# A change to a kernel

A Trainium2 kernel in raw Bass. Each change is traced through the code before it is run; then its result is given, and at the end why.

## The inputs

From the reference program:

~~~python
kernel_name = 'mk_decoder_preln_d2_seqx_r8_105e98'
~~~

The reference program's inputs, by name, type and shape:

~~~text
x: float32 [16, 128, 256]
ctx_1024: float32 [16, 128, 128]
mask_BxS2_bf1: bool [16, 128]
L0_attn_Wqkv: float32 [768, 256]
L0_attn_Wout: float32 [256, 256]
L0_xattn_Wq: float32 [256, 2048]
L0_xattn_Wk: float32 [128, 2048]
L0_xattn_Wv: float32 [128, 2048]
L0_xattn_Wo: float32 [2048, 256]
L0_xattn_gq: float32 [128]
L0_xattn_gk: float32 [128]
L0_ffn_router_weight: float32 [8, 256]
L0_ffn_sh_gate: float32 [1024, 256]
L0_ffn_sh_up: float32 [1024, 256]
L0_ffn_sh_down: float32 [256, 1024]
L0_ffn_r_gate: float32 [128, 256]
L0_ffn_r_up: float32 [128, 256]
L0_ffn_r_down: float32 [256, 128]
L1_attn_Wq: float32 [256, 256]
L1_attn_bq: float32 [256]
L1_attn_Wk: float32 [256, 64]
L1_attn_bk: float32 [64]
L1_attn_Wv: float32 [256, 64]
L1_attn_bv: float32 [64]
L1_attn_Wo: float32 [256, 256]
L1_attn_bo: float32 [256]
L1_xattn_Wq: float32 [256, 2048]
L1_xattn_Wk: float32 [128, 1024]
L1_xattn_Wv: float32 [128, 1024]
L1_xattn_Wo: float32 [2048, 256]
L1_ffn_gate_w: float32 [1024, 256]
L1_ffn_up_w: float32 [1024, 256]
L1_ffn_down_w: float32 [256, 1024]
~~~

## The kernel

This version passes the check below. Parts that the changes do not touch are left out, as marked.

~~~python
import numpy as np
import concourse.bass as bass
from concourse import mybir
from contextlib import ExitStack
F32 = mybir.dt.float32
BF16 = mybir.dt.bfloat16
F32R = mybir.dt.float32r
I32 = mybir.dt.int32
HIGH_BITS = -(1 << 12)
ALU = mybir.AluOpType
ACT = mybir.ActivationFunctionType
AX = mybir.AxisListType
P = 128
BATCHES = 16
PARTS = ((0, 0), (0, 1), (1, 0))
EMBED = 256
EC = EMBED // P
LN_EPS = 1e-5
NEG = -1e30
def nonneg(count):
    return max(count, 0) if isinstance(count, int) else count
class Chain:
    def __init__(self, engine, sem, per):
        self.engine, self.sem, self.per = engine, sem, per
    def start(self, batch):
        self.base, self.done = batch * self.per, 0
    def __call__(self, instruction):
        self.done += 1
        assert self.done <= self.per
        instruction.then_inc(self.sem, 1)
        self.engine.wait_ge(self.sem, self.base + self.done)
def pipeline(engine, step):
    step(0, 0, True, False, False)
    step(1, 1, True, True, False)
    step(2, 0, True, True, True)
    step(3, 1, True, True, True)
    with engine.Fori(4, BATCHES - 1, 2) as t:
        step(t, 0, True, True, True)
        step(t + 1, 1, True, True, True)
    step(BATCHES, 0, False, True, True)
    step(BATCHES + 1, 1, False, False, True)
SEMAPHORES = 50
class Core:
    def __init__(self, nc, ctx):
        self.nc, self.ctx = nc, ctx
        self.x = ctx.enter_context(nc.sbuf_tensor("x", [P, BATCHES * EMBED], F32))
        self.mean = ctx.enter_context(nc.sbuf_tensor("mean", [P, BATCHES], F32))
        self.variance = ctx.enter_context(nc.sbuf_tensor("variance", [P, BATCHES], F32))
        self.rstd = ctx.enter_context(nc.sbuf_tensor("rstd", [P, BATCHES], F32))
        self.minus_half = ctx.enter_context(nc.sbuf_tensor("minus_half", [P, BATCHES], F32))
        self.ident = ctx.enter_context(nc.sbuf_tensor("ident", [P, P], F32))
        self.ident_bf = ctx.enter_context(nc.sbuf_tensor("ident_bf", [P, P], BF16))
# ... lines 53 to 60 stand in the diff
        self.x_loaded = [ctx.enter_context(nc.semaphore(f"x_loaded_{c}")) for c in range(4)]
        self.weights_loaded = [ctx.enter_context(nc.semaphore(f"weights_loaded_{n}")) for n in range(6)]
    def batch_x(self, b):
        return self.x[:, bass.ds(b * EMBED, EMBED)]
    def column(self, tensor, b):
        return tensor[:, bass.ds(b, 1)]
class Layer:
    def __init__(self, core, n, name, ctx):
        self.parity, self.used = n % 2, 0
        self.core, self.nc, self.name, self.ctx = core, core.nc, name, ctx
        self.h = self.sbuf("h", [P, EMBED], F32)
        self.hT = self.sbuf("hT", [P, EC, P], F32)
        self.new_x = self.sbuf("new_x", [P, EMBED], F32)
        self.stats = self.sbuf("stats", [P, 6], F32)
        self.mean_var = self.sbuf("mean_var", [P, 2], F32)
        self.h_ready = self.sem("h_ready")
        self.hT_filled = self.sem("hT_filled")
        self.hT_ready = self.sem("hT_ready")
        self.y_filled = self.sem("y_filled")
        self.x_updated = self.sem("x_updated")
        self.tail_chain = self.sem("tail_chain")
    def sbuf(self, name, shape, dtype=F32):
        return self.ctx.enter_context(self.nc.sbuf_tensor(f"{self.name}_{name}", shape, dtype))
    def sem(self, name):
        self.used += 1
        return self.core.semaphores[self.parity][self.used - 1]
    def clear_last_layers_semaphores(self, sp):
        last = [s.num for s in self.core.semaphores[1 - self.parity]]
        assert last == list(range(last[0], last[0] + SEMAPHORES))
        sp.sem_clear(range(last[0], last[0] + SEMAPHORES))
    def pool_rstd(self, pool, b, steps):
        pool.wait_ge(self.tail_chain, steps * (b + 1))
        pool.tensor_tensor(self.core.column(self.core.rstd, b), self.core.column(self.core.variance, b),
                           self.core.minus_half[:, 0:1], ALU.pow)
    def dve_normalise(self, dve, b):
        dve.wait_ge(self.hT_filled, nonneg(b))
        dve.tensor_scalar(self.h[:, :], self.core.batch_x(b), self.core.column(self.core.mean, b),
                          self.core.column(self.core.rstd, b), ALU.subtract, ALU.mult)\
           .then_inc(self.h_ready, 1)
    def pe_transpose_h(self, pe, b, bank):
        pe.wait_ge(self.h_ready, b + 1)
        for c in range(EC):
            last = pe.transpose(bank[:, c * P:(c + 1) * P], self.h[:, c * P:(c + 1) * P],
                                self.core.ident[:, :])
        last.then_inc(self.hT_filled, 1)
    def act_copy_hT(self, act, b, bank):
        act.wait_ge(self.hT_filled, b + 1)
        act.activation(self.hT[:, :, :], bank[:, 0:EMBED].rearrange("p (c t) -> p c t", c=EC),
                       ACT.Copy).then_inc(self.hT_ready, 1)
    def dve_update_x(self, dve, b, y, chain, scale=None):
        dve.wait_ge(self.y_filled, b + 1)
# ... lines 112 to 116 left out
        update.then_inc(self.x_updated, 1)
        dve.wait_ge(self.x_updated, b + 1)
        self.dve_statistics(dve, b, chain)
    def dve_statistics(self, dve, b, chain):
        chain(dve.bn_stats(self.stats[:, :], self.new_x[:, :]))
        dve.tensor_scalar(self.core.batch_x(b), self.new_x[:, :], 1.0, None, ALU.mult)
        chain(dve.bn_aggr(self.mean_var[:, :], self.stats[:, :]))
        dve.tensor_scalar(self.core.column(self.core.mean, b), self.mean_var[:, 0:1], 1.0, None, ALU.mult)
        chain(dve.tensor_scalar(self.core.column(self.core.variance, b), self.mean_var[:, 1:2], LN_EPS,
                                None, ALU.add))
STATISTICS_STEPS = 3
def setup(nc, core, x_dram, ident_dram, weights):
    with ExitStack() as ctx:
        layer = Layer(core, 1, "setup", ctx)
# ... lines 131 to 134 left out
        PER = BATCHES // CHUNKS
# ... lines 136 to 140 left out
        def _(sp):
            for c in range(CHUNKS):
# ... lines 143 to 145 left out
                if c == 0:
                    sp.dma_start(core.ident[:, :], ident_dram).then_inc(ident_loaded, 16)
# ... lines 148 to 176 left out
def load_weights(sp, core, n, dram, parts=2):
# ... lines 178 to 183 left out
WEIGHT_PARTS = 2
SPLIT_COLUMNS = 6144
def batch_there(b):
    return not isinstance(b, int) or 0 <= b < BATCHES
def causal_attention(nc, core, dram, weights, next_weights, high_weights, low_weights):
    HEADS, D = 16, 16
    SLOTS = 4
    PER = HEADS // SLOTS
    SCALE = float(D) ** -0.5
    ROWS = 32
    TILE = 32
    HALF = D // 2
    n = 0
    with ExitStack() as ctx:
        layer = Layer(core, n, "causal", ctx)
        sem, sbuf = layer.sem, layer.sbuf
        region = core.region[n]
        at = 0
        def place(columns, pattern=None, **sizes):
            nonlocal at
            part = region[:, at:at + columns]
# ... lines 205 to 216 left out
        hT = [layer.hT, place(EC * P, "p (c t) -> p c t", c=EC)]
# ... lines 218 to 225 left out
        reciprocal = sbuf("reciprocal", [P, HEADS])
# ... lines 227 to 232 left out
        bank_h, bank_qk, bank_qkT = core.banks[5:8]
# ... lines 234 to 243 left out
        weights_high, weights_low, weights_split = sem("weights_high"), sem("weights_low"), sem("weights_split")
# ... lines 245 to 296 left out
            def step(t, s):
                if batch_there(t):
                    mask_maxima(t, s, 1)
                if batch_there(t + 1):
                    narrow_own_keys(t + 1, 1 - s)
                if batch_there(t):
                    split_weights(t, s)
                if batch_there(t + 1):
                    mask_maxima(t + 1, 1 - s, 0)
                if batch_there(t - 2):
                    layer.pool_rstd(pool, t - 2, STATISTICS_STEPS)
# ... lines 308 to 406 left out
            def update_x(b):
                dve.wait_ge(layer.y_filled, b + 1)
                dve.tensor_tensor(layer.new_x[:, :], core.batch_x(b), bank_qk[:, 0:EMBED], ALU.add)\
                   .then_inc(layer.x_updated, 1)
# ... lines 411 to 563 left out
        self.largest, self.scale, self.inverse = (layer.sbuf(f"{name}_{x}", [P, blocks])
                                                  for x in ("largest", "scale", "inverse"))
# ... lines 566 to 601 left out
def normed_cross_attention(nc, core, dram, next_weights, high_weights, low_weights):
    HEADS, D = 16, P
    GROUPS = 4
    PER = HEADS // GROUPS
# ... lines 606 to 608 left out
        layer = Layer(core, n, "cross1", ctx)
        sem, sbuf = layer.sem, layer.sbuf
        region = core.region[n % 2]
# ... lines 612 to 618 left out
        high = [sbuf(f"high{s}", [P, EC + 1, P], F32R) for s in range(2)]
        low = [sbuf(f"low{s}", [P, EC + 1, P], F32R) for s in range(2)]
        split_weights = (high_weights, low_weights)
# ... lines 622 to 624 left out
        maxima, shift, sums, reciprocal = small("maxima"), small("shift"), small("sums"), small("reciprocal")
# ... lines 626 to 628 left out
        bank_q, bank_k, bank_qT, bank_kT, bank_scores, bank_probsT, bank_out, bank_y = core.banks
# ... lines 630 to 632 left out
        high_ready, halves_ready = sem("high_ready"), sem("halves_ready")
# ... lines 634 to 688 left out
            def step(t, s):
                for g in range(GROUPS):
                    i = GROUPS * t + g
                    if there(i + 1):
                        rms_of_k(i + 1, (g + 1) % 2)
                    if there(i):
                        divide(i, g % 2)
                    if there(i + 1):
                        rms_of_q(i + 1, (g + 1) % 2)
                    if g == 2 and batch_there(t - 1):
                        layer.pool_rstd(pool, t - 1, STATISTICS_STEPS)
# ... lines 700 to 804 left out
            def update_x(b):
                dve.wait_ge(added, GROUPS * (b + 1))
                dve.tensor_tensor(layer.new_x[:, :], core.batch_x(b), bank_y[:, 0:EMBED], ALU.add)\
                   .then_inc(layer.x_updated, 1)
# ... lines 809 to 853 left out
            def turn_h(b, s):
                pe.wait_ge(layer.h_ready, b + 1)
                pe.wait_ge(context_loaded[s], loads(b, s))
                pe.wait_ge(kT_ready, nonneg(GROUPS * (b - 1) + 2))
                turn(bank_kT, [layer.h[:, 0:P], layer.h[:, P:2 * P], context[s][:, :]], layer.hT_filled)
# ... lines 859 to 938 left out
def masked_cross_attention(nc, core, dram, next_weights):
    HEADS, D = 16, P
# ... lines 941 to 943 left out
    PER = HEADS // GROUPS
    SCALE = float(D) ** -0.5
# ... lines 946 to 948 left out
    with ExitStack() as ctx:
        layer = Layer(core, n, "cross4", ctx)
        sem, sbuf = layer.sem, layer.sbuf
        region = core.region[n % 2]
        at = 0
        def weight(columns, pattern, **sizes):
            nonlocal at
            part = region[:, at:at + columns]
            at += columns
            return part.rearrange(pattern, **sizes)
# ... lines 959 to 968 left out
        hT = [layer.hT, sbuf("hT1", [P, EC, P])]
# ... lines 970 to 974 left out
        maxima, shift, sums, reciprocal = small("maxima"), small("shift"), small("sums"), small("reciprocal")
# ... lines 976 to 981 left out
        bank_q, bank_h, bank_scores = core.banks[0], core.banks[1], core.banks[2:4]
        bank_probsT, bank_out, bank_y = core.banks[4], core.banks[5], core.banks[6:8]
# ... lines 984 to 1032 left out
            def step(t, s):
                for g in range(GROUPS):
                    i = GROUPS * t + g
                    if there(i):
                        divide(i, g % 2)
                    if g == 0 and batch_there(t - 1):
                        round_slice(t - 1, 1 - s)
                    if g == 3 and batch_there(t - 1):
                        layer.pool_rstd(pool, t - 1, STATISTICS_STEPS)
            batches_in_turn(pool, step)
        @block.scalar
        def _(act):
# ... lines 1045 to 1058 left out
            def exponentials(i, x):
                act.wait_ge(shift_ready, i + 1)
                act.wait_ge(probsT_filled, nonneg(i - 1))
                for j in range(PER):
                    last = act.activation(probs[x][:, j, :], bank_scores[x][:, j * P:(j + 1) * P], ACT.Exp,
                                          scale=SCALE, bias=shift[x][:, j:j + 1])
# ... lines 1065 to 1088 left out
        def _(dve):
# ... lines 1090 to 1097 left out
            tail_step = Chain(dve, layer.tail_chain, STATISTICS_STEPS)
# ... lines 1099 to 1124 left out
            def update_x(b, s):
                dve.wait_ge(added, GROUPS * (b + 1))
                dve.tensor_tensor(layer.new_x[:, :], core.batch_x(b), bank_y[s][:, 0:EMBED], ALU.add)\
                   .then_inc(layer.x_updated, 1)
# ... lines 1129 to 1148 left out
        def _(pe):
            pe.wait_ge(core.weights_loaded[n], 16 * WEIGHT_PARTS)
            def fuse(k):
                if k >= 8:
                    pe.wait_ge(fused_ready[k % 2], (k - 8) // 2 + 1)
                bank = core.banks[k % 8]
# ... lines 1155 to 1174 left out
            def turn_h(b, s):
                pe.wait_ge(layer.h_ready, b + 1)
                pe.wait_ge(keys_loaded[s], loads(b, s))
                pe.wait_ge(layer.hT_ready, nonneg(b))
                turn(bank_h, [layer.h[:, 0:P], layer.h[:, P:2 * P], keys[s][:, :]], layer.hT_filled)
            def project_q(i, b, s, g):
                if g == 0:
                    pe.wait_ge(layer.hT_ready, b + 1)
# ... lines 1183 to 1209 left out
            def add_output(i, x, b, s, g):
                pe.wait_ge(headsT_ready, i + 1)
                if g == 0:
                    pe.wait_ge(layer.x_updated, nonneg(b - 1))
                for j in range(PER):
                    h = g * PER + j
                    last = pe.matmul(bank_y[s][:, 0:EMBED], headsT[x][:, j, :], wo[:, h, :],
                                     start=(h == 0), stop=(h == HEADS - 1))
                last.then_inc(added, 1)
            def step(t, s):
                for g in range(GROUPS):
# ... lines 1221 to 1228 left out
                    if g == 1 and batch_there(t + 1):
                        turn_h(t + 1, 1 - s)
                    if there(i + 1):
                        project_q(i + 1, b1, s1, g1)
                    if there(i - 1):
                        turn_probs(i - 1, g0 % 2)
                    if there(i - 2):
                        add_output(i - 2, g2 % 2, b2, s2, g2)
                    if there(i - 1):
                        weigh_context(i - 1, g0 % 2, b0, s0, g0)
# ... lines 1239 to 1394 stand in the diff
    GROUPS = 8
    PER = HEADS // GROUPS
    ROWS = PER * D
    SLOTS = P // ROWS
    SCALE = float(D) ** -0.5
    VW = 2 * D
    TILE = 2 * VW
    with ExitStack() as ctx:
        layer = Layer(core, n, "grouped", ctx)
        sem, sbuf = layer.sem, layer.sbuf
        region = core.region[n % 2]
        wq, wk, wo = (region[:, k * EC * EMBED:(k + 1) * EC * EMBED].rearrange("p (c n) -> p c n", c=EC)
                      for k in range(3))
        wv = region[:, 3 * EC * EMBED:3 * EC * EMBED + EC * GROUPS * D].rearrange("p (c n) -> p c n", c=EC)
# ... lines 1409 to 1422 left out
        reciprocal = sbuf("reciprocal", [P, HEADS])
# ... lines 1424 to 1436 left out
        def values_of(s, first, width):
            tiles = values[s].rearrange("p (i x) -> p i x", i=EC)[:, :, 0:P]
# ... lines 1439 to 1476 left out
            def step(t, s):
                if batch_there(t + 1):
                    narrow_q(t + 1, 1 - s)
                if batch_there(t - 2):
                    layer.pool_rstd(pool, t - 2, STATISTICS_STEPS)
                if batch_there(t + 2):
                    narrow_own_keys(t + 2, s)
# ... lines 1484 to 1557 left out
        def _(dve):
            heads_step = Chain(dve, heads_chain, 1)
            tail_step = Chain(dve, layer.tail_chain, STATISTICS_STEPS)
# ... lines 1561 to 1586 left out
            def update_x(b):
                dve.wait_ge(layer.y_filled, b + 1)
                dve.tensor_tensor(layer.new_x[:, :], core.batch_x(b), bank_misc[:, 0:EMBED], ALU.add)\
                   .then_inc(layer.x_updated, 1)
# ... lines 1591 to 1651 left out
            def project(wt):
                for m in range(EC):
                    for c in range(EC):
                        last = pe.matmul(bank_misc[:, m * P:(m + 1) * P], wt[:, c, m * P:(m + 1) * P],
                                         layer.hT[:, c, :], start=(c == 0), stop=(c == EC - 1))
                return last
# ... lines 1658 to 1675 left out
            def turn_h(b):
                pe.wait_ge(layer.h_ready, b + 1)
                for c in range(EC):
                    last = pe.transpose(bank_misc[:, c * P:(c + 1) * P], layer.h[:, c * P:(c + 1) * P],
                                        core.ident[:, :])
                last.then_inc(layer.hT_filled, 1)
# ... lines 1682 to 1732 left out
def mx_mlp(nc, core, dram, out):
    n = 5
    INTER = 1024
    TILES = INTER // P
    HALVES = INTER // 512
    GATE_UP_JOBS, WEIGHT_JOBS = 2 * EC * INTER // 512, 3 * EC * INTER // 512
    with ExitStack() as ctx:
        layer = Layer(core, n, "mx", ctx)
        sem, sbuf = layer.sem, layer.sbuf
        raw = core.region[n % 2]
        turned = core.region[1 - n % 2]
        w_gate = turned[:, 0:EC * INTER].rearrange("p (c n) -> p c n", c=EC)
        w_up = turned[:, EC * INTER:2 * EC * INTER].rearrange("p (c n) -> p c n", c=EC)
        w_down = turned[:, 2 * EC * INTER:3 * EC * INTER].rearrange("p (i n) -> p i n", i=TILES)
# ... lines 1747 to 1749 left out
        tanh = [sbuf(f"tanh{j}", [P, 512]) for j in range(HALVES)]
        gated = [sbuf(f"gated{j}", [P, 512]) for j in range(HALVES)]
        inner = [sbuf(f"inner{s}", [P, INTER]) for s in range(2)]
# ... lines 1753 to 1755 left out
        bank_h, bank_turn, bank_y = core.banks[0], core.banks[5:7], core.banks[7]
        bank_gate, bank_up = [core.banks[1], core.banks[3]], [core.banks[2], core.banks[4]]
# ... lines 1758 to 1761 left out
        half_filled, tanh_ready = sem("half_filled"), sem("tanh_ready")
        gated_ready, inner_ready = sem("gated_ready"), sem("inner_ready")
# ... lines 1764 to 1769 left out
            def step(t, s, front, middle, tail):
                if tail:
                    b = t - 2
                    sp.wait_ge(result_ready, b + 1)
                    sp.dma_start(out[bass.ds(b, 1), :, :].rearrange("b p e -> (b p) e"), result[s][:, :])\
                      .then_inc(stored[s], 16)
# ... lines 1776 to 1826 left out
        def _(dve):
            inner_step = Chain(dve, scale_chain, 5 * HALVES)
            h_step = Chain(dve, h_chain, 5)
            def step(t, s, front, middle, tail):
# ... lines 1831 to 1838 left out
                if middle:
                    b = t - 1
                    inner_step.start(b)
                    for j in range(HALVES):
# ... lines 1843 to 1846 left out
                        dve.scalar_tensor_tensor(gated[j][:, :], tanh[j][:, :], 1.0, bank_gate[j][:, :],
                                                 ALU.add, ALU.mult).then_inc(gated_ready, 1)
                        dve.wait_ge(gated_ready, i + 1)
                        dve.tensor_tensor(inner[1 - s][:, j * 512:(j + 1) * 512], gated[j][:, :], bank_up[j][:, :],
                                          ALU.mult).then_inc(inner_ready, 1)
                        dve.wait_ge(inner_rounded, nonneg(i - HALVES + 1))
                        dve.wait_ge(inner_ready, i + 1)
                        dve_scale(dve, inner[1 - s][:, j * 512:(j + 1) * 512], scratch[j], inner_step,
                                  2 * LEAST_SCALE, inner_scaled)
                if tail:
                    b = t - 2
                    dve.wait_ge(layer.y_filled, b + 1)
                    dve.wait_ge(stored[s], nonneg(16 * (b // 2) if isinstance(b, int) else (b - s) * 8))
                    dve.scalar_tensor_tensor(result[s][:, :], bank_y[:, 0:EMBED], 0.5, core.batch_x(b),
                                             ALU.mult, ALU.add).then_inc(result_ready, 1)
            pipeline(dve, step)
        @block.tensor
        def _(pe):
            def turn_weights(jobs):
                for k in jobs:
                    pe.wait_ge(weights_ready, nonneg(k - 1))
                    for i in range(4):
                        if k < GATE_UP_JOBS:
                            w, c, half = k // (2 * EC), k // 2 % EC, k % 2
                            at = w * EC * INTER + (4 * half + i) * EMBED + c * P
                        else:
                            tile, c = 2 * (k - GATE_UP_JOBS) + i // EC, i % EC
                            at = 2 * EC * INTER + c * INTER + tile * P
# ... lines 1875 to 1879 left out
            def step(t, s, front, middle, tail):
                def down(b, tiles):
                    for m in tiles:
                        if m % 4 == 0:
                            pe.wait_ge(innerT_ready, HALVES * b + m // 4 + 1)
                        last = pe.matmul(bank_y[:, 0:EMBED], innerT[:, m, :], w_down[:, m, :],
                                         start=(m == 0), stop=(m == TILES - 1))
                    return last
                for j in range(HALVES):
                    if middle:
                        b = t - 1
                        pe.wait_ge(layer.hT_ready, b + 1)
                        pe.wait_ge(inner_ready, nonneg(HALVES * (b - 1) + j + 1))
# ... lines 1893 to 1897 left out
                    if tail:
                        b = t - 2
                        pe.wait_ge(inner_rounded, HALVES * b + j + 1)
                        pe.wait_ge(innerT_ready, nonneg(HALVES * (b - 1) + j + 1))
# ... lines 1902 to 1912 left out
                if front:
                    pe.wait_ge(layer.hT_ready, nonneg(t))
# ... lines 1915 to 1917 left out
                    last.then_inc(layer.hT_filled, 1)
                if tail:
                    down(t - 2, range(TILES // 2, TILES)).then_inc(layer.y_filled, 1)
            pipeline(pe, step)
def evens_first(a):
    return a.reshape(*a.shape[:-1], -1, 8, 2).swapaxes(-1, -2).reshape(a.shape)
# ... lines 1924 to 1940 left out
def chunks(w):
    k, n = w.shape
    return w.reshape(k // P, P, n).transpose(1, 0, 2).reshape(P, -1)
def by_head(w):
    k, n = w.shape
    return w.reshape(k, n // P, P).transpose(2, 1, 0).reshape(P, -1)
def per_query_head(w):
    return np.repeat(w.reshape(*w.shape[:-1], 8, 1, 8), 4, axis=-2).reshape(*w.shape[:-1], -1)
def by_slot(w):
# ... lines 1950 to 1955 stand in the diff
    layers = [
# ... lines 1957 to 1965 stand in the diff
        [v["L1_ffn_gate_w"].reshape(-1, P, EMBED).transpose(1, 0, 2).reshape(P, -1),
         v["L1_ffn_up_w"].reshape(-1, P, EMBED).transpose(1, 0, 2).reshape(P, -1),
         v["L1_ffn_down_w"].reshape(EC, P, -1).transpose(1, 0, 2).reshape(P, -1)],
    ]
    return [np.concatenate(parts, axis=1) for parts in layers]
def build(nc, core_inputs, out):
    with ExitStack() as ctx:
        core = Core(nc, ctx)
# ... lines 1974 to 1986 stand in the diff
    values = {name: np.asarray(a) for name, a in inputs.items()}
    arrays = {"x": values["x"], "context": values["ctx_1024"], **constants()}
    arrays["gains"] = np.stack([values["L0_xattn_gq"], values["L0_xattn_gk"]], axis=1)
    head_of_row = (np.arange(P)[:, None] % 32 // 8 == np.arange(4)[None, :]).astype(np.float32)
    arrays["grouped_columns"] = np.concatenate(
        [values["L1_attn_bq"].reshape(EC, P).T, per_query_head(values["L1_attn_bk"]).reshape(EC, P).T, head_of_row],
        axis=1)
    arrays["grouped_rows"] = np.concatenate([values["L1_attn_bv"], values["L1_attn_bo"]])[None, :]
    arrays["mask"] = values["mask_BxS2_bf1"].T.view(np.uint8)
    for n, w in enumerate(packed_weights(values)):
# ... lines 1997 to 1999 left out
    drams = {name: nc.dram_tensor(f"in_{name}", a.shape, mybir.dt.from_np(a.dtype), kind="ExternalInput").ap()
             for name, a in arrays.items()}
    out = nc.dram_tensor("out", arrays["x"].shape, F32, kind="ExternalOutput").ap()
# ... lines 2003 to 2005 left out
~~~

## The check

Each version is built for the chip and then run in the instruction-level simulator with its race detector on. The run must end, and the outputs must be finite and agree with the reference within bounds. A version can fail by a data race, a semaphore race, a deadlock, NaN or inf, wrong values, a read of memory that it has not written, or a refusal by the build. The simulator fills memory that was never written with NaN and refuses most reads of bytes that still belong to an earlier tile. The race detector takes semaphore waits and drains, with what follows from them, as order. Queue order serves between TensorE's matmuls and transposes, except in the row-tile case below; on another engine it does not order a compute instruction's write after an earlier compute instruction's read, whatever the distance. It also counts as data races, when nothing orders them, two engines on one PSUM bank and 32-partition quadrant, reads included; two matmuls from different row tiles of one tiling mode into one bank and quadrant; and two Pool instructions in which different Q7 cores both read or both write the same 16 partitions, the cores being counted from each operand's start partition. A wait on an engine's compute instruction covers its earlier compute instructions. Most reads of SBUF or PSUM bytes last written under another tensor's name are refused, padding included.

## Change 1, to the kernel above

~~~diff
--- before.py
+++ after.py
@@ -53,8 +53,7 @@
         self.minus_ident_bf = ctx.enter_context(nc.sbuf_tensor("minus_ident_bf", [P, P], BF16))
         self.ones_bf = ctx.enter_context(nc.sbuf_tensor("ones_bf", [P, P], BF16))
         self.ones = ctx.enter_context(nc.sbuf_tensor("ones", [P, P], F32))
-        self.region = [ctx.enter_context(nc.sbuf_tensor("weights_even", [P, 10240], F32)),
-                       ctx.enter_context(nc.sbuf_tensor("weights_odd", [P, 12288], F32))]
+        self.region = [ctx.enter_context(nc.sbuf_tensor("weights_even", [P, 10240], F32)), None]
         self.banks = [ctx.enter_context(nc.psum_tensor(f"bank{n}", [P, 512], F32)) for n in range(8)]
         self.semaphores = [[ctx.enter_context(nc.semaphore(f"layer_{parity}_{k}")) for k in range(SEMAPHORES)]
                            for parity in ("even", "odd")]
@@ -1239,156 +1238,259 @@
             batches_in_turn(pe, step)
 def gated_mlp(nc, core, dram, next_weights):
     n = 2
-    INTER, ROUTED, EXPERTS = 1024, 128, 8
-    TILES = INTER // P
-    HALVES = 2
-    PER = TILES // HALVES
+    INTER, EXPERTS = 1024, 8
+    TILES = INTER // P + 1
+    QUAD = 4
+    QUADS = BATCHES // QUAD
+    LAST = TILES - 1
+    PER_TILE = 2 * EC * P + EMBED
+    ROUTER_AT = TILES * PER_TILE
+    COLUMNS = ROUTER_AT + EC * EXPERTS
     with ExitStack() as ctx:
         layer = Layer(core, n, "mlp", ctx)
         sem, sbuf = layer.sem, layer.sbuf
         region = core.region[n % 2]
-        at = 0
-        def weight(chunk, width):
-            nonlocal at
-            part = region[:, at:at + chunk * width].rearrange("p (c n) -> p c n", c=chunk)
-            at += chunk * width
-            return part
-        w_gate, w_up, w_down = weight(EC, INTER), weight(EC, INTER), weight(TILES, EMBED)
-        r_gate, r_up, r_down, router = weight(EC, ROUTED), weight(EC, ROUTED), weight(1, EMBED), weight(EC, EXPERTS)
-        tanh = [sbuf(f"tanh{j}", [P, 512]) for j in range(HALVES + 1)]
-        gated = [sbuf(f"gated{j}", [P, 512]) for j in range(HALVES + 1)]
-        inner = sbuf("inner", [P, TILES + 1, P])
-        top = sbuf("top", [P, EXPERTS])
-        gap, ratio, both, share, weight_half = (sbuf(f"router{k}", [P, 1]) for k in range(5))
-        x_routed = sbuf("x_routed", [P, EMBED])
-        bank_h, bank_routed, bank_y = core.banks[0], core.banks[5], core.banks[6]
-        bank_gate, bank_up = [core.banks[1], core.banks[3]], [core.banks[2], core.banks[4]]
-        PARTS = HALVES + 1
-        part_filled, tanh_ready = sem("part_filled"), sem("tanh_ready")
-        gated_ready, inner_ready = sem("gated_ready"), sem("inner_ready")
-        router_chain, gap_ready, ratio_ready = sem("router_chain"), sem("gap_ready"), sem("ratio_ready")
+        split_weights = [sbuf(f"{name}_weights", [P, COLUMNS], F32R) for name in ("high", "low")]
+        h = sbuf("all_h", [P, QUAD, EMBED])
+        hT = [sbuf(f"{name}_hT", [P, EC, QUAD * P], F32R) for name in ("high", "low")]
+        tanh = [sbuf(f"tanh{s}", [P, QUAD * P]) for s in range(2)]
+        gated = [sbuf(f"gated{s}", [P, QUAD * P]) for s in range(2)]
+        inner = [sbuf(f"inner{s}", [P, QUAD * P]) for s in range(2)]
+        halves = [[sbuf(f"{name}_inner{s}", [P, QUAD * P], F32R) for name in ("high", "low")] for s in range(2)]
+        x_routed = sbuf("x_routed", [P, QUAD, EMBED])
+        top = sbuf("top", [P, QUAD, EXPERTS])
+        gap, ratio, both, share, weight_half = (sbuf(f"router{k}", [P, QUAD]) for k in range(5))
+        bank_h, bank_y = core.banks[0:2], core.banks[6:8]
+        bank_gate, bank_up = [core.banks[2], core.banks[4]], [core.banks[3], core.banks[5]]
+        weights_high, weights_low = sem("weights_high"), sem("weights_low")
+        high_ready, low_ready = sem("high_ready"), sem("low_ready")
+        logits_filled, top_ready, gap_ready = sem("logits_filled"), sem("top_ready"), sem("gap_ready")
+        ratio_ready, share_chain = sem("ratio_ready"), sem("share_chain")
+        tile_filled, tanh_ready, gated_ready = sem("tile_filled"), sem("tanh_ready"), sem("gated_ready")
+        inner_ready, inner_high, inner_low = sem("inner_ready"), sem("inner_high"), sem("inner_low")
+        tile_down, routed_added = sem("tile_down"), sem("routed_added")
         block = ctx.enter_context(nc.Block())
-        def gate_of(j):
-            return bank_gate[j][:, :] if j < HALVES else bank_routed[:, 0:ROUTED]
-        def up_of(j):
-            return bank_up[j][:, :] if j < HALVES else bank_routed[:, ROUTED:2 * ROUTED]
-        ORDER = [HALVES, 0, 1]
+        def of_tile(weights, k):
+            return weights[:, k * PER_TILE:(k + 1) * PER_TILE]
+        def router_of(weights):
+            return weights[:, ROUTER_AT:COLUMNS]
+        DOWN_STEPS = LAST + QUAD
+        def downs(i):
+            q, k = divmod(i, TILES)
+            return nonneg(DOWN_STEPS * q + (DOWN_STEPS if k == LAST else k + 1))
+        def y_of(banks, j):
+            return banks[j // 2][:, j % 2 * EMBED:(j % 2 + 1) * EMBED]
         @block.sync
         def _(sp):
             layer.clear_last_layers_semaphores(sp)
             load_weights(sp, core, n + 1, next_weights)
         @block.gpsimd
         def _(pool):
-            def step(t, s, front, middle, tail):
-                if middle:
-                    layer.pool_rstd(pool, t - 1, STATISTICS_STEPS + 1)
-            pipeline(pool, step)
+            def low_inner(i):
+                pool.wait_ge(inner_high, i + 1)
+                pool.wait_ge(tile_down, downs(i - 2))
+                pool.tensor_tensor(halves[i % 2][1][:, :], inner[i % 2][:, :],
+                                   halves[i % 2][0][:, :].bitcast(F32), ALU.subtract).then_inc(inner_low, 1)
+            for q in range(QUADS + 1):
+                for k in range(TILES):
+                    if q < QUADS:
+                        low_inner(TILES * q + k)
+                    if q > 0 and 3 <= k < 3 + QUAD:
+                        layer.pool_rstd(pool, QUAD * (q - 1) + k - 3, STATISTICS_STEPS)
         @block.scalar
         def _(act):
-            def step(t, s, front, middle, tail):
-                if front:
-                    act.wait_ge(part_filled, nonneg(PARTS * t))
-                    layer.act_copy_hT(act, t, bank_h)
-                    for k, j in enumerate(ORDER):
-                        width = 512 if j < HALVES else ROUTED
-                        act.wait_ge(part_filled, PARTS * t + k + 1)
-                        act.wait_ge(gated_ready, nonneg(PARTS * (t - 1) + k + 1))
-                        act.activation(tanh[j][:, 0:width], gate_of(j), ACT.Tanh, scale=0.5).then_inc(tanh_ready, 1)
-                        if k == 0:
-                            act.wait_ge(gap_ready, t + 1)
-                            act.wait_ge(router_chain, nonneg(3 * t))
-                            act.activation(ratio[:, :], gap[:, :], ACT.Exp).then_inc(ratio_ready, 1)
-            pipeline(act, step)
+            act.wait_ge(core.weights_loaded[n], 16 * WEIGHT_PARTS)
+            def high_weights(k):
+                act.activation(of_tile(split_weights[0], k), of_tile(region, k), ACT.Copy).then_inc(weights_high, 1)
+            act.activation(router_of(split_weights[0]), router_of(region), ACT.Copy)
+            high_weights(0)
+            high_weights(1)
+            def high_h(q):
+                for c in range(EC):
+                    act.wait_ge(layer.hT_filled, EC * q + c + 1)
+                    act.wait_ge(tile_filled, TILES * q)
+                    act.activation(hT[0][:, c, :], bank_h[c][:, :], ACT.Copy).then_inc(high_ready, 1)
+            def tanh_of_gate(i):
+                act.wait_ge(tile_filled, i + 1)
+                act.wait_ge(gated_ready, nonneg(i - 1))
+                act.activation(tanh[i % 2][:, :], bank_gate[i % 2][:, :], ACT.Tanh, scale=0.5).then_inc(tanh_ready, 1)
+            def high_inner(i):
+                act.wait_ge(inner_ready, i + 1)
+                act.wait_ge(tile_down, downs(i - 2))
+                act.wait_ge(inner_low, nonneg(i - 1))
+                act.activation(halves[i % 2][0][:, :], inner[i % 2][:, :], ACT.Copy).then_inc(inner_high, 1)
+            def exponent(q):
+                act.wait_ge(gap_ready, q + 1)
+                act.wait_ge(share_chain, 3 * q)
+                act.activation(ratio[:, :], gap[:, :], ACT.Exp).then_inc(ratio_ready, 1)
+            high_h(0)
+            for q in range(QUADS):
+                for k in range(TILES):
+                    i = TILES * q + k
+                    if i > 0:
+                        high_inner(i - 1)
+                    tanh_of_gate(i)
+                    if k == 1:
+                        exponent(q)
+                    if q == 0 and k + 2 < TILES:
+                        high_weights(k + 2)
+                if q + 1 < QUADS:
+                    high_h(q + 1)
+            high_inner(TILES * QUADS - 1)
         @block.vector
         def _(dve):
-            router_step = Chain(dve, router_chain, 3)
-            tail_step = Chain(dve, layer.tail_chain, STATISTICS_STEPS + 1)
-            def step(t, s, front, middle, tail):
-                def gate(b, k):
-                    i, j = PARTS * b + k, ORDER[k]
-                    width = 512 if j < HALVES else ROUTED
-                    tiles = inner[:, j * PER:j * PER + width // P, :].rearrange("p j t -> p (j t)")
+            share_step = Chain(dve, share_chain, 3)
+            tail_step = Chain(dve, layer.tail_chain, STATISTICS_STEPS)
+            def low_weights(k):
+                dve.wait_ge(weights_high, k + 1)
+                dve.tensor_tensor(of_tile(split_weights[1], k), of_tile(region, k),
+                                  of_tile(split_weights[0], k).bitcast(F32), ALU.subtract).then_inc(weights_low, 1)
+            def normalise(q, j):
+                b = QUAD * q + j
+                dve.wait_ge(layer.hT_filled, EC * q)
+                dve.tensor_scalar(h[:, j, :], core.batch_x(b), core.column(core.mean, b), core.column(core.rstd, b),
+                                  ALU.subtract, ALU.mult).then_inc(layer.h_ready, 1)
+            def low_h(q):
+                for c in range(EC):
+                    dve.wait_ge(high_ready, EC * q + c + 1)
+                    dve.tensor_tensor(hT[1][:, c, :], bank_h[c][:, :], hT[0][:, c, :].bitcast(F32), ALU.subtract)\
+                       .then_inc(low_ready, 1)
+            def gate(i):
+                dve.wait_ge(tanh_ready, i + 1)
+                dve.wait_ge(inner_ready, nonneg(i - 1))
+                dve.scalar_tensor_tensor(gated[i % 2][:, :], tanh[i % 2][:, :], 1.0, bank_gate[i % 2][:, :],
+                                         ALU.add, ALU.mult).then_inc(gated_ready, 1)
+                dve.wait_ge(gated_ready, i + 1)
+                dve.wait_ge(inner_high, nonneg(i - 1))
+                dve.wait_ge(inner_low, nonneg(i - 1))
+                dve.tensor_tensor(inner[i % 2][:, :], gated[i % 2][:, :], bank_up[i % 2][:, :], ALU.mult)\
+                   .then_inc(inner_ready, 1)
+            def best_two(q):
+                dve.wait_ge(logits_filled, q + 1)
+                dve.wait_ge(gap_ready, q)
+                for j in range(QUAD):
+                    last = dve.max(top[:, j, :], bank_h[0][:, j * EXPERTS:(j + 1) * EXPERTS])
+                last.then_inc(top_ready, 1)
+                dve.wait_ge(top_ready, q + 1)
+                dve.wait_ge(ratio_ready, q)
+                dve.tensor_tensor(gap[:, :].unsqueeze(2), top[:, :, 1:2], top[:, :, 0:1], ALU.subtract)\
+                   .then_inc(gap_ready, 1)
+            def shares(q):
+                share_step.start(q)
+                dve.wait_ge(ratio_ready, q + 1)
+                dve.wait_ge(routed_added, QUAD * q)
+                share_step(dve.tensor_scalar(both[:, :], ratio[:, :], 1.0, 2.0, ALU.add, ALU.mult))
+                share_step(dve.reciprocal(share[:, :], both[:, :]))
+                share_step(dve.scalar_tensor_tensor(weight_half[:, :], ratio[:, :], 1.0, share[:, :],
+                                                    ALU.add, ALU.mult))
+            def add_routed(q):
+                dve.wait_ge(tile_down, downs(TILES * q))
+                dve.wait_ge(layer.x_updated, QUAD * q)
+                for j in range(QUAD):
+                    dve.scalar_tensor_tensor(x_routed[:, j, :], y_of(bank_h, j), weight_half[:, j:j + 1],
+                                             core.batch_x(QUAD * q + j), ALU.mult, ALU.add).then_inc(routed_added, 1)
+            def update_x(q, j):
+                b = QUAD * q + j
+                dve.wait_ge(tile_down, DOWN_STEPS * q + LAST + j // 2 * 2 + 2)
+                dve.wait_ge(routed_added, b + 1)
+                dve.scalar_tensor_tensor(layer.new_x[:, :], y_of(bank_y, j), 0.5, x_routed[:, j, :],
+                                         ALU.mult, ALU.add).then_inc(layer.x_updated, 1)
+                dve.wait_ge(layer.x_updated, b + 1)
+                tail_step.start(b)
+                layer.dve_statistics(dve, b, tail_step)
+            for j in range(QUAD):
+                normalise(0, j)
+            dve.wait_ge(weights_high, 1)
+            dve.tensor_tensor(router_of(split_weights[1]), router_of(region), router_of(split_weights[0]).bitcast(F32),
+                              ALU.subtract)
+            low_weights(0)
+            low_h(0)
+            low_weights(1)
+            for q in range(QUADS):
+                for k in range(TILES):
+                    gate(TILES * q + k)
                     if k == 0:
-                        dve.wait_ge(layer.y_filled, nonneg(b))
-                        dve.wait_ge(gap_ready, nonneg(b))
-                        dve.wait_ge(ratio_ready, nonneg(b))
-                    dve.wait_ge(tanh_ready, i + 1)
-                    dve.wait_ge(inner_ready, nonneg(i - PARTS + 1))
-                    dve.scalar_tensor_tensor(gated[j][:, 0:width], tanh[j][:, 0:width], 1.0, gate_of(j),
-                                             ALU.add, ALU.mult).then_inc(gated_ready, 1)
-                    if k == 0:
-                        dve.max(top[:, :], bank_routed[:, 2 * ROUTED:2 * ROUTED + EXPERTS])
-                    dve.wait_ge(gated_ready, i + 1)
-                    dve.tensor_tensor(tiles, gated[j][:, 0:width], up_of(j), ALU.mult).then_inc(inner_ready, 1)
-                    if k == 0:
-                        dve.wait_ge(inner_ready, i + 1)
-                        dve.tensor_tensor(gap[:, :], top[:, 1:2], top[:, 0:1], ALU.subtract)\
-                           .then_inc(gap_ready, 1)
-                if front:
-                    layer.dve_normalise(dve, t)
-                if middle:
-                    gate(t - 1, PARTS - 1)
-                    b = t - 1
-                    router_step.start(b)
-                    tail_step.start(b)
-                    dve.wait_ge(ratio_ready, b + 1)
-                    dve.wait_ge(layer.y_filled, b + 1)
-                    router_step(dve.tensor_scalar(both[:, :], ratio[:, :], 1.0, 2.0, ALU.add, ALU.mult))
-                    router_step(dve.reciprocal(share[:, :], both[:, :]))
-                    router_step(dve.scalar_tensor_tensor(weight_half[:, :], ratio[:, :], share[:, 0:1], share[:, :],
-                                                         ALU.mult, ALU.add))
-                    tail_step(dve.scalar_tensor_tensor(x_routed[:, :], bank_y[:, EMBED:2 * EMBED], weight_half[:, 0:1],
-                                                       core.batch_x(b), ALU.mult, ALU.add))
-                    dve.scalar_tensor_tensor(layer.new_x[:, :], bank_y[:, 0:EMBED], 0.5, x_routed[:, :],
-                                             ALU.mult, ALU.add).then_inc(layer.x_updated, 1)
-                    dve.wait_ge(layer.x_updated, b + 1)
-                    layer.dve_statistics(dve, b, tail_step)
-                if front:
-                    gate(t, 0)
-                    gate(t, 1)
-            pipeline(dve, step)
+                        best_two(q)
+                    if k == 1:
+                        shares(q)
+                    if q > 0 and k in (1, 2):
+                        update_x(q - 1, 2 * k - 2)
+                        update_x(q - 1, 2 * k - 1)
+                    if k == 3:
+                        add_routed(q)
+                    if q + 1 < QUADS and 4 <= k < 4 + QUAD:
+                        normalise(q + 1, k - 4)
+                    if q == 0 and k + 2 < TILES:
+                        low_weights(k + 2)
+                if q + 1 < QUADS:
+                    low_h(q + 1)
+            for j in range(QUAD):
+                update_x(QUADS - 1, j)
         @block.tensor
         def _(pe):
-            pe.wait_ge(core.weights_loaded[n], 16 * WEIGHT_PARTS)
-            def step(t, s, front, middle, tail):
-                if front:
-                    pe.wait_ge(layer.hT_ready, nonneg(t))
-                    layer.pe_transpose_h(pe, t, bank_h)
-                if middle:
-                    b = t - 1
-                    pe.wait_ge(layer.x_updated, nonneg(b))
-                    pe.wait_ge(inner_ready, PARTS * b + 1)
-                    pe.matmul(bank_y[:, EMBED:2 * EMBED], inner[:, TILES, :], r_down[:, 0, :], start=True, stop=True)
-                    for j in range(HALVES):
-                        pe.wait_ge(inner_ready, nonneg(PARTS * b + j + 2))
-                        for m in range(j * PER, (j + 1) * PER):
-                            last = pe.matmul(bank_y[:, 0:EMBED], inner[:, m, :], w_down[:, m, :],
-                                             start=(m == 0), stop=(m == TILES - 1))
-                    last.then_inc(layer.y_filled, 1)
-                if front:
-                    pe.wait_ge(layer.hT_ready, t + 1)
-                    def project(out, wt, m):
-                        for c in range(EC):
-                            last = pe.matmul(out, wt[:, c, m * P:(m + 1) * P], layer.hT[:, c, :],
-                                             start=(c == 0), stop=(c == EC - 1))
-                        return last
-                    for k, j in enumerate(ORDER):
-                        if j == HALVES:
-                            pe.wait_ge(gap_ready, nonneg(t))
-                            pe.wait_ge(inner_ready, nonneg(PARTS * (t - 1) + k + 1))
-                            project(bank_routed[:, 0:ROUTED], r_gate, 0)
-                            project(bank_routed[:, ROUTED:2 * ROUTED], r_up, 0)
-                            for c in range(EC):
-                                last = pe.matmul(bank_routed[:, 2 * ROUTED:2 * ROUTED + EXPERTS], layer.hT[:, c, :],
-                                                 router[:, c, :], start=(c == 0), stop=(c == EC - 1))
+            def turn_h(q):
+                pe.wait_ge(layer.h_ready, QUAD * (q + 1))
+                pe.wait_ge(routed_added, QUAD * q)
+                for c in range(EC):
+                    for j in range(QUAD):
+                        last = pe.transpose(bank_h[c][:, j * P:(j + 1) * P], h[:, j, c * P:(c + 1) * P],
+                                            core.ident[:, :])
+                    last.then_inc(layer.hT_filled, 1)
+            def route(q):
+                pe.wait_ge(low_ready, EC * (q + 1))
+                pe.wait_ge(weights_low, 1)
+                jobs = [(c, a, b) for c in range(EC) for a, b in PARTS]
+                for j in range(QUAD):
+                    for m, (c, a, b) in enumerate(jobs):
+                        at = ROUTER_AT + c * EXPERTS
+                        last = pe.matmul(bank_h[0][:, j * EXPERTS:(j + 1) * EXPERTS], hT[a][:, c, j * P:(j + 1) * P],
+                                         split_weights[b][:, at:at + EXPERTS],
+                                         start=(m == 0), stop=(m == len(jobs) - 1))
+                last.then_inc(logits_filled, 1)
+            def gate_and_up(i, k):
+                if i < TILES:
+                    pe.wait_ge(weights_low, k + 1)
+                pe.wait_ge(inner_ready, nonneg(i - 1))
+                jobs = [(c, a, b) for c in range(EC) for a, b in PARTS]
+                for which, bank in enumerate((bank_gate[i % 2], bank_up[i % 2])):
+                    for m, (c, a, b) in enumerate(jobs):
+                        at = k * PER_TILE + (which * EC + c) * P
+                        last = pe.matmul(bank[:, :], split_weights[b][:, at:at + P], hT[a][:, c, :],
+                                         start=(m == 0), stop=(m == len(jobs) - 1))
+                last.then_inc(tile_filled, 1)
+            def down(q, k):
+                i = TILES * q + k
+                at = k * PER_TILE + 2 * EC * P
+                pe.wait_ge(inner_low, i + 1)
+                if k == 0:
+                    pe.wait_ge(top_ready, q + 1)
+                if k == 1:
+                    pe.wait_ge(layer.x_updated, QUAD * q)
+                for j in range(QUAD):
+                    for m, (a, b) in enumerate(PARTS):
+                        if k == 0:
+                            start, stop = m == 0, m == len(PARTS) - 1
                         else:
-                            pe.wait_ge(inner_ready, nonneg(PARTS * (t - 1) + k + 1))
-                            for m in range(PER):
-                                project(bank_gate[j][:, m * P:(m + 1) * P], w_gate, j * PER + m)
-                            for m in range(PER):
-                                last = project(bank_up[j][:, m * P:(m + 1) * P], w_up, j * PER + m)
-                        last.then_inc(part_filled, 1)
-            pipeline(pe, step)
+                            start, stop = k == 1 and m == 0 and j % 2 == 0, k == LAST and m == len(PARTS) - 1
+                        last = pe.matmul(y_of(bank_h if k == 0 else bank_y, j),
+                                         halves[i % 2][a][:, j * P:(j + 1) * P], split_weights[b][:, at:at + EMBED],
+                                         start=start, stop=stop, skip_group_check=(k > 0))
+                    if k == LAST or j == QUAD - 1:
+                        last.then_inc(tile_down, 1)
+            turn_h(0)
+            for q in range(QUADS):
+                route(q)
+                for k in range(TILES):
+                    gate_and_up(TILES * q + k, k)
+                    if q > 0 and k == 0:
+                        down(q - 1, LAST)
+                    if k >= 2 and k < LAST:
+                        down(q, k - 2)
+                if q + 1 < QUADS:
+                    turn_h(q + 1)
+                down(q, LAST - 2)
+                down(q, LAST - 1)
+            down(QUADS - 1, LAST)
 def grouped_attention(nc, core, dram, next_weights):
     n = 3
     HEADS, D = 32, 8
@@ -1950,6 +2052,9 @@
     return w.reshape(2, 4, 2, 16, -1).transpose(0, 2, 1, 3, 4).reshape(w.shape)
 def by_tile(w):
     return w.reshape(2, 4, 4, 8, -1).transpose(1, 0, 2, 3, 4).reshape(w.shape)
+def by_inner_tile(gate, up, down):
+    tiles = [slice(k, k + P) for k in range(0, gate.shape[0], P)]
+    return [part for t in tiles for part in (chunks(gate[t].T), chunks(up[t].T), chunks(down[:, t].T))]
 def packed_weights(v):
     wqkv = v["L0_attn_Wqkv"]
     wq, wk, wv = wqkv.reshape(3, EMBED, EMBED)
@@ -1957,9 +2062,9 @@
         [chunks(np.concatenate([evens_first(wq.T), evens_first(wk.T)], axis=1)), chunks(wv.T),
          chunks(by_slot(v["L0_attn_Wout"].T))],
         [chunks(v["L0_xattn_Wq"]), v["L0_xattn_Wk"], by_head(v["L0_xattn_Wv"]), chunks(v["L0_xattn_Wo"])],
-        [chunks(v["L0_ffn_sh_gate"].T), chunks(v["L0_ffn_sh_up"].T), chunks(v["L0_ffn_sh_down"].T),
-         chunks(v["L0_ffn_r_gate"].T), chunks(v["L0_ffn_r_up"].T), chunks(v["L0_ffn_r_down"].T),
-         chunks(v["L0_ffn_router_weight"].T)],
+        by_inner_tile(v["L0_ffn_r_gate"], v["L0_ffn_r_up"], v["L0_ffn_r_down"])
+        + by_inner_tile(v["L0_ffn_sh_gate"], v["L0_ffn_sh_up"], v["L0_ffn_sh_down"])
+        + [chunks(v["L0_ffn_router_weight"].T)],
         [chunks(v["L1_attn_Wq"]), chunks(per_query_head(v["L1_attn_Wk"])), chunks(by_tile(v["L1_attn_Wo"])),
          chunks(v["L1_attn_Wv"])],
         [by_head(v["L1_xattn_Wq"]), by_head(v["L1_xattn_Wk"]), by_head(v["L1_xattn_Wv"]), chunks(v["L1_xattn_Wo"])],
@@ -1974,13 +2079,15 @@
         weights = [core_inputs[f"weights_{n}"] for n in range(6) if f"weights_{n}" in core_inputs]
         setup(nc, core, core_inputs["x"], core_inputs["identity"], weights)
         with nc.sbuf_tensor("high_weights", [P, SPLIT_COLUMNS], F32R) as high_weights, \
-                nc.sbuf_tensor("low_weights", [P, SPLIT_COLUMNS], F32R) as low_weights:
+                nc.sbuf_tensor("low_weights", [P, SPLIT_COLUMNS], F32R) as low_weights, \
+                nc.sbuf_tensor("weights_odd_early", [P, 12288], F32) as core.region[1]:
             causal_attention(nc, core, core_inputs, weights[0], weights[1], high_weights, low_weights)
             normed_cross_attention(nc, core, core_inputs, weights[2], high_weights, low_weights)
-        gated_mlp(nc, core, core_inputs, weights[3])
-        grouped_attention(nc, core, core_inputs, weights[4])
-        masked_cross_attention(nc, core, core_inputs, weights[5])
-        mx_mlp(nc, core, core_inputs, out)
+        with nc.sbuf_tensor("weights_odd_late", [P, 6144], F32) as core.region[1]:
+            gated_mlp(nc, core, core_inputs, weights[3])
+            grouped_attention(nc, core, core_inputs, weights[4])
+            masked_cross_attention(nc, core, core_inputs, weights[5])
+            mx_mlp(nc, core, core_inputs, out)
 def kernel(**inputs):
     import concourse.bacc as bacc
     from concourse.bass_utils import run_bass_kernel_spmd
~~~

### Trace

1. Hunks, in order.
- `Core`: `weights_odd` leaves the constructor; `region[1]` starts as `None`.
- `gated_mlp`: rewritten for 4 quads of 4 batches and 9 tiles. New float32r `split_weights`, `hT`, `halves`; `bank_h` = banks 0-1, gate/up = 2-5, `bank_y` = 6-7; new semaphores; `pipeline` replaced by unrolled loops.
- `by_inner_tile`, `packed_weights`: the routed tile is packed first, then eight shared tiles, then the router.
- `build`: `region[1]` is `weights_odd_early` [P,12288] for layers 0-1 and `weights_odd_late` [P,6144] for layers 2-5.

2. Is `region[1]` used while `None`, or is 6144 too narrow? `setup` runs before the first `with`. The lines of `setup` and `load_weights` that name a region are left out. Layer 3 weights are loaded in `gated_mlp`, inside the late scope. `grouped_attention` needs 3·512+128 columns for weights. `mx_mlp` `raw` needs 3·2·1024 = 6144, an exact fit; `turned` is `weights_even`. Lines 1409-1422 are left out. The printed uses fit.

3. Layout. `PER_TILE` = 512+256 = 768, `ROUTER_AT` = 6912, `COLUMNS` = 6928 ≤ 10240. `chunks(gate[t].T)` gives 256 columns, up 256, down 256, matching `at = k * PER_TILE + (which * EC + c) * P` and `+ 2 * EC * P`. Tile 0 is the routed one, and `down` sends k == 0 to `bank_h`. Packing and reads agree.

4. SBUF bytes per partition in this layer. Core: x 16384, four columns 256, ident 512, three bf16 768, ones 512, `weights_even` 40960: 59392. Late region 24576. Layer base 1024+2048+1024+32 = 4128. `split_weights` 55424, `all_h` 4096, `hT` 8192, tanh/gated/inner 12288, `halves` 8192, `x_routed` 4096, router about 210. Total about 180,600, far below 208 KiB. Semaphores: 6+17 = 23 of 50.

5. Operands. Pool reads only SBUF (`inner`, `halves`), all from partition 0. Each VectorE instruction has one PSUM tensor input at most. `dve.max` reads 8 PSUM columns. Matmuls take float32r on both sides with outputs of 8, 256 or 512 columns, within a bank. The Trainium skill does not say whether those widths suit float32r; no printed line shows a refusal.

6. Split weights. ACT copies the router, then `high_weights(0)` increments; DVE's `wait_ge(weights_high, 1)` covers both. The router's low half precedes `low_weights(0)`, so `weights_low >= 1` in `route` covers it. `gate_and_up` waits `k + 1` for i < 9. The next layer's load into `weights_even` lies in the next block.

7. `tile_down` counts. `DOWN_STEPS` = 12: tiles 0-7 add one each, tile 8 adds four. `downs(0)` = 1, `downs(8)` = 12, `downs(9)` = 13, `downs(35)` = 48. `downs(-1)`: divmod gives (-1, 8), 0. `downs(-2)`: -12+8, clipped to 0. `update_x(0,0)` waits 10 (j = 0, 1 of bank 6 done), `update_x(0,2)` waits 12. So DVE reads bank 6 while PE writes only bank 7. `down(q,1)` waits `x_updated >= 4q` before rewriting banks 6-7.

8. PSUM flags. In `bank_y`, `start` is set at k = 1, m = 0 for j = 0 and 2 only. The Trainium skill, PSUM page, states that the first start clears the written bits of the whole bank and a later group on disjoint columns overwrites first, then adds. j = 1 and 3 use columns 256-511, so the sums are right. For k == 0 and `route`, each group finishes before the next start, which clears bits, not data.

9. `bank_h` life, q = 0 to 1. `turn_h(1)` waits `routed_added >= 4`, covering `add_routed(0)` and the earlier `best_two(0)`. ACT reads `bank_h[0]` at `hT_filled >= 3` while PE writes bank 1. DVE `low_h` waits `high_ready`, so ACT and DVE never share a bank. `route` waits `low_ready >= 2(q+1)`. `down(q,0)` waits `top_ready`. `hT` rewrite: `high_h(1)` waits `tile_filled >= 9`; DVE's earlier read of `hT[0]` reaches ACT through `low_ready`, PE, `tile_filled`. Ordered.

10. Gate banks and halves. `gate_and_up(i)` waits `inner_ready >= i-1`, which is tile i-2 on the same banks, itself behind `tanh_ready`. `high_inner(i)` waits `downs(i-2)` and `inner_low >= i-1`. `gate(i)` waits `inner_high` and `inner_low` at i-1 before rewriting `inner`. No gap.

11. Deadlock at the quad edge? PE: gu(8), `turn_h(1)`, down(0,6), down(0,7), `route(1)`, gu(9), down(0,8). ACT: high_inner(7), tanh(8), `high_h(1)`, high_inner(8), tanh(9). high_inner(7) needs down(0,5), issued after gu(7). high_inner(8) needs `downs(6)` = 7, from down(0,6), which needs only `inner_low >= 7`. down(0,8) needs `low_inner(8)`, needing 7 as well. high_inner(10) needs 12, from down(0,8). DVE `update_x(0,·)` follows gate(10), gate(11); Pool's `low_inner` up to 11 has no rstd before it. PE down(1,1) after gu(12) needs `x_updated >= 4`, given after gate(11). `pool_rstd(0)` after `low_inner(12)` needs `tail_chain >= 3`, already there. Last quad: down(3,8) needs `low_inner(35)` after `high_inner(35)`. No cycle.

12. Router scalars. `gap` rewrite waits `ratio_ready >= q`; `exponent` waits `share_chain >= 3q`; `shares` waits `routed_added >= 4q`; `top` rewrite waits `gap_ready >= q`. Value: old ratio·share+share, new (ratio+1)·share, both 0.5.

13. `x_routed`, `new_x`, `batch_x`. `add_routed(1)` waits `x_updated >= 4`. `new_x` is rewritten after the chain waits of `dve_statistics`, which cover the `batch_x` copy. That copy writes x after `routed_added >= b+1`. `h` rewrite waits `hT_filled >= 2q`.

14. `rstd`. `pool_rstd` has no increment. It writes column b of quad q-1; does DVE read it unordered? `normalise(q+1, ·)` reads columns of quad q+1, disjoint ones. The earlier read of column b by `normalise` precedes `tail_chain`. The next reader is in the next block. With q = 4 the loop serves batches 12-15, needing `tail_chain` up to 48, which 16·3 supplies. All 16 columns get written.

15. Same-engine leftovers. `tanh` rewrite waits `gated_ready >= i-1`; `gated` rewrite waits `inner_ready >= i-1`. `both` and `share` of quad q+1 are rewritten after chain waits of quad q. Wait targets on `tile_down` of 10 and 12 are exact counts from one engine.

16. Precision: `PARTS` drops only low×low, so the result is close to float32.

17. Weighing. No printed line shows a fault. Remaining risk lies in lines left out: uses of the narrower late region and of `region[1]` in `setup`, and builder checks on float32r. The riskiest new access is DVE's read of bank 6 during `down(q, LAST)`, closed by `wait_ge(tile_down, DOWN_STEPS * q + LAST + j // 2 * 2 + 2)`. The forecast is a pass.

Verdict before the run: it passes the check (chance of passing: 66 in 100).

### Result

The version passed the check. It also gave the right result on a Trainium2 chip.

## Why change 1 passed

A near version failed with a data race:

~~~text
PsumBankConflict: PSUM bank conflict (core 0): DVE READ(bank6) and the earlier PE WRITE(bank6) both use PSUM bank 6, partitions 0-31, and nothing orders them: the earlier instruction is PE instruction #4090 and engine DVE is only synchronized with PE instructions through #4087.
Prior Instruction I-6773 :  PE Matmult out=[dt.float32@bank6_set+256:[[512, 128], [1, 256]]] in=[dt.float32r@mlp_high_weights_set+6656:[[6928, 128], [1, 256]], dt.float32r@mlp_low_inner1_set+128:[[512, 128], [1, 128]]] start_tensor_calc=False stop_tensor_calc=True tile_size=(128, 128) tile_position=(0, 0)  update:S[layer_even_21]++1
[cut]
~~~

From that version to this one:

~~~diff
--- before.py
+++ after.py
@@ -1392,5 +1392,5 @@
             def update_x(q, j):
                 b = QUAD * q + j
-                dve.wait_ge(tile_down, DOWN_STEPS * q + LAST + j + 1)
+                dve.wait_ge(tile_down, DOWN_STEPS * q + LAST + j // 2 * 2 + 2)
                 dve.wait_ge(routed_added, b + 1)
                 dve.scalar_tensor_tensor(layer.new_x[:, :], y_of(bank_y, j), 0.5, x_routed[:, j, :],
~~~

The tightest spot is `update_x` reading `bank_y` while `down(q, LAST)` finishes. `y_of` packs two batches per bank: j = 0 in columns 0-255 of bank 6, j = 1 in 256-511. The last tile increments `tile_down` once per j, so `DOWN_STEPS * q + LAST + j // 2 * 2 + 2` holds both reads until the whole bank is written.

The near version waited `... + LAST + j + 1`, releasing j = 0 one increment early. The message names the PE side: `bank6_set+256` and `mlp_low_inner1_set+128` are j = 1, `+6656` = 8·768+512 is tile 8's down weights, and `layer_even_21` counts out to `tile_down`. The gap from #4087 to #4090 equals j = 1's three `PARTS` matmuls.

The read is likely `update_x(3, 0)`, waiting 45 instead of 46. Tile 35 uses `inner1`, and in earlier quads the preceding `gate` already orders DVE, through `tanh_ready` and `tile_filled`, behind a `gate_and_up` issued after `down(q, LAST)`.

The rule is in the message and in the Trainium skill's "PSUM — Partial Sum Buffer": two engines on one bank and quadrant collide even on disjoint columns, raising an error and corrupting reads. No chip run of the near version is shown; this version gave the right result on the chip.

The trace in hindsight. Steps 7 and 17 decided it, naming the `tile_down` wait that separates this version from the failing one.

Step 4 is false: in "1024+2048+1024+32 = 4128", the layer's `hT` [P, 2, 128] takes 1024 bytes, so the base is 3104 and the total about 179,600.

Step 7's "DVE reads bank 6 while PE writes only bank 7" is false for the quad traced, q = 0: `gate(10)` already places DVE after all of `down(0, 8)`. The wait decides only at q = 3, with targets 46 and 48.

Steps 2 and 5 rested on left-out lines and unknown float32r rules; the build and chip result settle `region[1]`, the 6144-column region and the matmul widths.

To carry over. When a change packs several outputs into one PSUM bank and quadrant and increments a semaphore per output, check that each reader's wait covers every write to that bank and quadrant that nothing else orders against the read, not just its own columns. Test it on the final trip, where no later cross-engine wait supplies the order.
